# A change to a kernel

A Trainium2 kernel in raw Bass. Each change is traced through the code before it is run; then its result is given, and at the end why.

## The inputs

From the reference program:

~~~python
kernel_name = 'mk_conv_attn_hybrid_d2_conv_nhwc128_cf4e64'
~~~

The reference program's inputs, by name, type and shape:

~~~text
x: float32 [8, 56, 56, 128]
L0_conv_w_in: float32 [128, 128]
L0_conv_b_in: float32 [128]
L0_conv_dw_w: float32 [128, 1, 3, 3]
L0_conv_dw_b: float32 [128]
L0_conv_bn_g: float32 [128]
L0_conv_bn_b: float32 [128]
L0_conv_bn_m: float32 [128]
L0_conv_bn_v: float32 [128]
L0_conv_w_off: float32 [128, 72]
L0_conv_b_off: float32 [72]
L0_conv_w_msk: float32 [128, 36]
L0_conv_b_msk: float32 [36]
L0_conv_w_out: float32 [128, 128]
L0_conv_b_out: float32 [128]
L0_conv_ln1_g: float32 [128]
L0_conv_ln1_b: float32 [128]
L0_conv_w_fc1: float32 [128, 512]
L0_conv_b_fc1: float32 [512]
L0_conv_w_fc2: float32 [512, 128]
L0_conv_b_fc2: float32 [128]
L0_conv_ln2_g: float32 [128]
L0_conv_ln2_b: float32 [128]
L0_conv_gamma1: float32 [128]
L0_conv_gamma2: float32 [128]
L1_attn_W1: float32 [256, 16]
L1_attn_b1: float32 [16]
L1_attn_w2: float32 [16, 1]
L1_attn_b2: float32 [1]
L1_ffn_gate_w: float32 [64, 128]
L1_ffn_gate_b: float32 [64]
L1_ffn_weight1: float32 [64, 129, 512]
L1_ffn_weight2: float32 [64, 513, 128]
~~~

## The kernel

This version passes the check below. Parts that the changes do not touch are left out, as marked.

~~~python
import concourse.bass as bass
from concourse import mybir
from contextlib import ExitStack
F32 = mybir.dt.float32
I32 = mybir.dt.int32
U32 = mybir.dt.uint32
ALU = mybir.AluOpType
ACT = mybir.ActivationFunctionType
AX_X = mybir.AxisListType.X
AX_XY = mybir.AxisListType.XY
P = 128
C = 128
H = W = 56
S = H * W
GROUPS, CG, TAPS = 4, 32, 9
HP = H + 2
PATCHES = HP * HP
NPATCH = (PATCHES + P - 1) // P
SUB = 64
NSUB = S // SUB
SAMPLES = GROUPS // 2 * TAPS
BAND_ROWS = 8
BAND = BAND_ROWS * W
NBAND = H // BAND_ROWS
BAND_SUBS = BAND // SUB
PARAMS = GROUPS // 2 * TAPS * 3
NBLK = (S + P - 1) // P
A = 16
ROWS8 = P // A
CHUNK = 1024
E = 64
K_TOP = 8
HID = 512
EPS = 1e-5
GATHER_SLOTS = 4
PIECE = 3
X1_SLOTS = 10
TANH_COLUMNS = 10240
PLACES = 4
FLOOR_MAGIC = 8388608.0
RSQRT_MAGIC = 1597463007.0 - 2.0 ** 30 - 2.0 ** 22
def blk_rows(k):
    return min(P, S - k * P)
def patch_rows(i):
    return min(P, PATCHES - i * P)
def chunks_of(k):
    tiles = k + 1
    n = -(-tiles * P // CHUNK)
    cuts = [tiles * i // n for i in range(n + 1)]
    return [list(range(cuts[i], cuts[i + 1])) for i in range(n)]
def chunk_width(tiles):
    return sum(blk_rows(j) for j in tiles)
EARLY = 5
FRONT = 10072
class Views:
    def __init__(self, tensor, at=0):
        self.tensor, self.at = tensor, at
    def take(self, size):
        self.at += size
        return self.tensor[:, self.at - size:self.at]
def key_column(odd, k):
    return (EARLY * P + S) - k * P - blk_rows(k) if odd else k * P
def value_place(odd, k):
    return NBLK + EARLY - 1 - k if odd else k
def x1_place(odd, k):
    return ((NBLK if odd else 0) + k) % X1_SLOTS
def column_in_chunk(odd, tiles, j):
    return key_column(odd, j) - key_column(odd, tiles[-1] if odd else tiles[0])
ROW_T = 28
ROW_P = S // ROW_T
TURNS = ROW_T // 4
PER = 4
STEPS = E // PER
LATE_SLOTS = 4
SLOTS_AT = (19600, 15504, 11408, 7312)
ROUTE_AT = (2.0, 5.0, 8.0, 11.0)
EXPERT_GAP = .2
COMBINE_GAP = 1.0
LOW = -3.0e38
CUT = 448
CHUNK_INDEX = {}
UNIT_INDEX = {}
GROUP_INDEX = {}
QUAD_INDEX = {}
def group_units(k, place):
    cols = blk_rows(k) // 32
    return [place * cols + col for col in range(cols)]
for _k in range(NBLK):
    for _c, _tiles in enumerate(chunks_of(_k)):
        CHUNK_INDEX[_k, _c] = len(CHUNK_INDEX)
        for _s in range(blk_rows(_k) // ROWS8):
            UNIT_INDEX[_k, _c, _s] = len(UNIT_INDEX)
        for _p in range(PLACES):
            GROUP_INDEX[_k, _c, _p] = len(GROUP_INDEX)
        for _p in range(-(-len(_tiles) // 4)):
            QUAD_INDEX[_k, _c, _p] = len(QUAD_INDEX)
CHUNKS, UNITS, QUADS = len(CHUNK_INDEX), len(UNIT_INDEX), len(QUAD_INDEX)
GROUPS_SCORED = len(GROUP_INDEX)
def group_of(k, c, s):
    return k, c, s // (blk_rows(k) // 32)
UNIT_GROUP = [GROUP_INDEX[group_of(*u)] for u in UNIT_INDEX]
def tanh_ring():
    places, at = [], 0
    for k, c, s in UNIT_INDEX:
        w = chunk_width(chunks_of(k)[c])
        at = 0 if at + w > TANH_COLUMNS else at
        places.append((at, at + w))
        at += w
    return places
TANH_AT = tanh_ring()
def tanh_before(i):
    lo, hi = TANH_AT[i]
    for j in range(i - 1, i - UNITS - 1, -1):
        a, b = TANH_AT[j % UNITS]
        if a < hi and lo < b:
            return j
TANH_BEFORE = [tanh_before(i) for i in range(UNITS)]
SLOT_OF = [0, 1, 2, 3] * 10 + [0, 1, 2] * 3
def gather_slot(t):
    return SLOT_OF[t]
SLOT_USES = [sum(gather_slot(t) == b for t in range(NSUB)) for b in range(GATHER_SLOTS)]
def slot_use(t):
    return sum(gather_slot(u) == gather_slot(t) for u in range(t))
def last_user(t):
    for u in range(t - 1, t - NSUB - 1, -1):
        if gather_slot(u % NSUB) == gather_slot(t):
            return u
DUE_BLOCKS = 24.6
EARLY_BANKS = 4
CHAIN_URGENT = 2.262
SAMPLE_URGENT = 1.269
READY = 0.714
SHARE = (1.689, 8.934, 34.382)
CHAIN_BEGIN = 0.625
HANDOFF = 0.1
TENSOR_HANDOFF = 0.1
STRETCH = {"pe": 1.323, "act": 1.066, "dve": 0.991}
DMA_US = 2.3
TABLE_US = 1.3
GATHER_US = 1.25
HANDOFFS = {"sp": DMA_US, "pool": DMA_US, "pe": TENSOR_HANDOFF}
CHAIN = ("turn", "mix", "turn_mid", "hidden", "mlp_out", "turn_norm", "keys")
CHAIN_AT = (.0, .1, .27, .37, .5, .75, .85)
LATE_SIDE = ("u_turn", "u_pool", "u_last", "e_hid", "e_turn", "e_out", "c_mix")
LATE_SP = ("u_in", "u_out", "u_tokens", "w_in", "w_out", "e_store", "c_expert", "c_in", "c_x", "c_store", "w2_in", "l_in",
           "l_w", "l_store", "l_save")
SIDE = ("image_in", "project_in", "patches", "conv", "offsets", "route", "logits") + LATE_SIDE
SIDE_READER = {"conv": "act"}
FIRST = ("image_in", "project_in", "patches")
LASTS = {
    ("pe", "image_in"): .7, ("pe", "project_in"): 1.9, ("pe", "patches"): .7, ("pe", "conv"): 9.0, ("pe", "offsets"): 1.8,
    ("pe", "turn"): .35, ("pe", "mix"): .9, ("pe", "turn_mid"): .35, ("pe", "hidden"): 1.9, ("pe", "mlp_out"): 1.4,
    ("pe", "turn_norm"): .35, ("pe", "keys"): .9, ("pe", "route"): .35, ("pe", "logits"): .45,
    ("dve", "image_in"): .7, ("dve", "project_in"): .7, ("dve", "patches"): .8, ("dve", "offsets"): 4.7, ("dve", "weights"): 3.0,
    ("dve", "weigh"): 3.2, ("dve", "sample"): 2.7, ("dve", "turn"): .35, ("dve", "mix"): 3.9, ("dve", "turn_mid"): .35, ("dve", "mlp_out"): 3.9, ("dve", "norm"): 3.2,
    ("dve", "turn_norm"): .35, ("dve", "keys"): 1.1, ("dve", "mask"): .35, ("dve", "finish"): 1.1, ("dve", "norm2"): 2.9, ("dve", "route"): .4, ("dve", "logits"): .4,
    ("act", "conv"): .6, ("act", "offsets"): .3, ("act", "hidden"): 1.3,
    ("dve", "u_max"): 3.5, ("dve", "u_match"): 3.5, ("dve", "u_differ"): 4.2, ("act", "u_exp"): 2.9, ("dve", "u_mul"): 4.5,
    ("pe", "u_turn"): .9, ("dve", "u_turn"): .7, ("pe", "u_pool"): 2.0, ("dve", "u_pool"): .4,
    ("pe", "u_last"): .4, ("dve", "u_last"): .5,
    ("pe", "e_hid"): 1.8, ("dve", "e_hid"): .7, ("pe", "e_turn"): .9, ("dve", "e_turn"): .4, ("act", "e_gelu"): 1.9,
# ... lines 162 to 169 left out
def lasts(engine, step):
    what = step[0]
    if (engine, what) in LASTS:
# ... lines 173 to 175 left out
    if engine == "pool":
        return SAMPLES * GATHER_US
    tiles = chunks_of(step[1])[step[2]]
    w = chunk_width(tiles)
# ... lines 180 to 230 left out
    def at(age, engine, what, *place):
        return age, engine, (what, *place)
    def before(engine, what, i, count, ring=1):
        return at(0, engine, what, i - ring) if i >= ring else at(1, engine, what, count - 1)
# ... lines 235 to 322 left out
    for engine, step in list(out):
        if (engine, step[0]) in kinds:
            out[engine, step].append((0, engine, kinds[engine, step[0]]))
        kinds[engine, step[0]] = step
    for engine, step in list(out):
# ... lines 328 to 330 left out
def simulate(need, due, todo, earlier=(), early=(), stretch={}):
# ... lines 332 to 341 left out
    def add(n, engine, step):
        ready[engine].append((due(n, step), n, step))
    def begin(n, engine, step, at, end):
        nonlocal serial
        events.append((end, serial, "free", engine, n, step))
        events.append((end + HANDOFFS.get(engine, HANDOFF), serial + 1, "done", engine, n, step))
        serial += 2
    known = set(todo)
    for n, engine, step, at in earlier:
# ... lines 351 to 357 left out
    for n, engine, step in todo:
        before = {(n - age, e, s) for age, e, s in need.get((n, engine, step), need[engine, step])} & known
# ... lines 360 to 408 left out
def in_order(times):
    out = {}
    for (n, e, step), _ in sorted(times.items(), key=lambda x: (x[1], x[0][0])):
        out.setdefault(e, []).append((n, step))
    return out
def list_schedule(images=20):
    due, need = due_times(), needs()
    def due_of(n, step):
        return n * DUE_BLOCKS + due[step]
    times = simulate(need, due_of, [(n, e, s) for n in range(images) for e, s in need], stretch=STRETCH)
    for m in range(3, images - 3):
        start = times[m, "dve", ("sample", 0)]
        period = times[m + 1, "dve", ("sample", 0)] - start
        if all(abs(times[m + 1, e, s] - times[m, e, s] - period) < 1e-6 for e, s in need):
            return {(e, s): times[m, e, s] - start for e, s in need}, period
    raise ValueError("the images do not follow each other alike")
def late_steps(units):
    out, due = {}, {}
    def at(engine, what, *place):
        return 0, engine, (what, *place)
    def put(when, engine, step, *before):
        out[engine, step] = list(before)
        due[step] = when
# ... lines 432 to 522 left out
    for engine in ("pe", "dve", "act", "sp"):
# ... lines 524 to 535 left out
    def due_of(n, step):
        if step[0] in SIDE and (n, step) not in read:
            return 4 * DUE_BLOCKS
        if n == 0 and step[0] in FIRST:
            return FIRST.index(step[0]) - 2 * DUE_BLOCKS
        return n * DUE_BLOCKS + due[step]
# ... lines 542 to 546 left out
def last_order(schedule, images):
    times, period = schedule
    late, late_due = late_steps(units_of(images))
    due, need = {**due_times(), **late_due}, {**needs(), **late}
    def due_of(n, step):
        return n * DUE_BLOCKS + due[step]
    at = [(n, e, s, (n - (images - 1)) * period + t) for (e, s), t in times.items() for n in (images - 2, images - 1)]
    todo = [x[:3] for x in at if x[3] >= 0] + [(images - 1, e, s) for e, s in late]
    return in_order(simulate(need, due_of, todo, [x for x in at if x[3] < 0]))
def units_of(images):
    whole = list(range(images - 1))
    return [whole[i:i + 2] for i in range(0, len(whole), 2)]
def order_of(engine, schedule):
    times, period = schedule
    out = []
    for (e, step), t in times.items():
        if e == engine:
            age = int(t // period)
            if not -1 <= age <= 1:
                raise ValueError("a step is too far from its image")
            out.append((t - age * period, age, step))
    out.sort()
    return [(age, step) for _, age, step in out]
class Line:
    def __init__(self, sem, per_image, step=1):
        self.sem, self.per_image, self.step = sem, per_image, step
    @property
    def lead(self):
        return self.per_image * self.step
    def after(self, image, i):
        return image * self.lead + (self.lead + (i + 1) * self.step)
    def free(self, image, i, ring):
        return self.after(image, i - ring if i >= ring or self.per_image % ring == 0 else -1)
def network(nc, io, x2_d, xln2_d, logits_d, patches_d, chosen_d, expert_d, out, images):
    with ExitStack() as ctx:
        def sb(name, shape, dt=F32):
            return ctx.enter_context(nc.sbuf_tensor(name, shape, dt))
        def ps(name, shape):
            return ctx.enter_context(nc.psum_tensor(name, shape, F32))
        def sem(name):
            return ctx.enter_context(nc.semaphore(name))
        ident = sb("ident", [P, P])
        earlier = sb("earlier", [P, P])
        score_w = sb("score_w", [P, 4, 32])
        grid = sb("grid", [P, BAND_SUBS, 2 * SAMPLES])
        base_index = sb("base_index", [P, SAMPLES])
        chan = sb("chan", [P, 6])
        dw = sb("dw", [P, TAPS])
        early = sb("early", [P, TAPS * C + 2 + C + 2 * PARAMS + PARAMS])
        views = Views(early)
        taps = views.take(TAPS * C).rearrange("p (t c) -> p t c", c=C)
        bn = views.take(2)
        w_in = views.take(C)
        w_par = views.take(2 * PARAMS).rearrange("p (h c) -> p h c", h=2)
        b_par = views.take(PARAMS)
        w_out = sb("w_out", [P, C])
        w_fc1 = sb("w_fc1", [C, HID])
        w_fc2 = sb("w_fc2", [P, HID // P, C])
        rows = sb("rows", [P, 2 * C])
        biased = sb("biased", [P, C])
        b_hid = sb("b_hid", [P, HID // P])
        affine = sb("affine", [P, 6, C])
        w_key = sb("w_key", [C, ROWS8, A])
        w_q = sb("w_q", [C, ROWS8, A])
        own_row = sb("own_row", [P, P])
        spread = sb("spread", [P, P])
        tiny = sb("tiny", [P, 3])
        gate_w = sb("gate_w", [C, E])
        gate_b = sb("gate_b", [E, 1])
        pool_mem = sb("pool_mem", [P, FRONT + NBAND * BAND_SUBS * SAMPLES * 5 + GATHER_SLOTS * SAMPLES * 4 * CG])
        views = Views(pool_mem)
        x_band = views.take(2 * 4 * C)[:112].rearrange("p (b q c) -> p b q c", b=2, q=4)
        x_pad = views.take(HP * HP).rearrange("p (a b) -> p a b", b=HP)
        xp_flat = views.take(PATCHES + HP + 2)
        patch = views.take(2 * 4 * C).rearrange("p (b g c k) -> p b g c k", b=2, g=GROUPS, k=4)
        h_band = views.take(BAND)
        xy = views.take(BAND_SUBS * SAMPLES * 2).rearrange("p (t s a) -> p t s a", s=SAMPLES, a=2)
        cell = views.take(BAND_SUBS * SAMPLES * 2).rearrange("p (t s a) -> p t s a", s=SAMPLES, a=2)
        flat = views.take(BAND_SUBS * SAMPLES).rearrange("p (t s) -> p t s", s=SAMPLES)
        mask = views.take(BAND_SUBS * SAMPLES).rearrange("p (t s) -> p t s", s=SAMPLES)
        upper, lower = cell[:, :, :, 0], cell[:, :, :, 1]
        stat = views.take(BAND_SUBS * 2)
        assert views.at <= FRONT
        views.at = FRONT
        index = views.take(NBAND * BAND_SUBS * SAMPLES).bitcast(I32).rearrange("p (g a) -> p g a", g=NBAND)
        corner_w = views.take(NBAND * BAND_SUBS * SAMPLES * 4).rearrange("p (g t a) -> p g t a", g=NBAND, t=BAND_SUBS)
        gathered = views.take(GATHER_SLOTS * SAMPLES * 4 * CG).rearrange("p (b a) -> p b a", b=GATHER_SLOTS)
        y = sb("y", [P, 2, 2, 2 * CG])
        x_tok = sb("x_tok", [P, 2, C])
        mid = sb("mid", [P, C])
        hid = sb("hid", [P, HID // P, P])
        x1 = sb("x1", [P, X1_SLOTS, C])
        ln_a = sb("ln_a", [P, C])
        ln_b = sb("ln_b", [P, C])
        chainT = sb("chainT", [P, P])
        bst = sb("bst", [P, 6])
        mv = sb("mv", [P, 2])
        rstd = sb("rstd", [P, 1])
        newton = sb("newton", [P, 2])
        key_rep = sb("key_rep", [P, EARLY * P + S])
        query = sb("query", [P, NBLK * A])
        values = sb("values", [P, NBLK + EARLY, C + 1])
        tanh = sb("tanh", [P, TANH_COLUMNS])
        expo = sb("expo", [P, 2, CHUNK])
        expoT = sb("expoT", [P, 2, 4, P])
        den = sb("den", [P, 2])
        x2 = sb("x2", [P, 2, C])
        xln2 = sb("xln2", [P, 2, C])
        xln2T = sb("xln2T", [C, P])
        logit = sb("logit", [E, 2, P])
        late = Views(early)
        pooled = late.take(E * images).rearrange("p (e n) -> p e n", n=images)
        bias1 = late.take(E * (HID // P)).rearrange("p (e c) -> p e c", e=E)
        bias2 = late.take(C)
        acc = late.take(C)
        top = late.take(K_TOP)
        neg = late.take(1)
        total = late.take(2)
        late = Views(pool_mem)
        score = late.take(S)
        chosen = late.take(S)
        chosenT = late.take(2 * 4 * P)[:ROW_P].rearrange("p (b z r) -> p b z r", b=2, z=4)
        tokens = late.take(2 * 2 * 4 * C)[:ROW_P].rearrange("p (b h z c) -> p b h z c", b=2, h=2, z=4)
        assert late.at <= FRONT
        late = Views(pool_mem)
        w12 = late.take(3 * PER * HID).rearrange("p (b e h) -> p b e h", b=3, e=PER)
        act1 = late.take(2 * HID).rearrange("p (b h) -> p b h", b=2)
        pre = late.take((HID // P) * E * images).rearrange("p (c e n) -> p c e n", c=HID // P, e=E)
        outs = late.take(C)
        assert late.at <= FRONT
        late = Views(pool_mem)
        expert = late.take(images * C).rearrange("p (n c) -> p n c", n=images)
        picked = late.take(S)
        resid = late.take(4 * 4 * C)[:ROW_P].rearrange("p (b c) -> p b c", b=4)
        assert late.at <= FRONT
        slots = [pool_mem[:, at:at + 2 * PER * HID].rearrange("p (w e h) -> p w e h", w=2, e=PER)
                 for at in SLOTS_AT]
        tanh_flat = tanh[:]
        score7 = tanh_flat[:E, 0:S]
        chosen7 = tanh_flat[:E, S:2 * S]
        chosenT7 = tanh_flat[:ROW_P, 2 * S:2 * S + ROW_T * E].rearrange("p (t e) -> p t e", e=E)
        tokens7 = key_rep[:ROW_P, :ROW_T * C].rearrange("p (t c) -> p t c", c=C)
        resid7 = values[:].rearrange("p a b -> p (a b)")[:ROW_P, :ROW_T * C]
        expo_flat = expo[:].rearrange("p a b -> p (a b)")
        act7 = expo_flat[:, 0:2 * HID].rearrange("p (b h) -> p b h", b=2)
        pre7 = expoT[:].rearrange("p b z r -> p (b z r)")[:, 0:(HID // P) * E].rearrange("p (c e n) -> p c e n", e=E, n=1)
        outs7 = hid[:, 0:2]
        expert7 = x_tok[:E, 0]
        score_ps = ps("score_ps", [P, 2, CHUNK])
        turn_ps = ps("turn_ps", [P, 4, P])
        value_ps = ps("value_ps", [P, 512])
        chain_ps = ps("chain_ps", [P, 512])
        side_ps = ps("side_ps", [P, 512])
        flat_bank = [turn_ps[:].rearrange("p a b -> p (a b)"), chain_ps[:]]
        hid_bank = [score_ps[:, 0, :512], score_ps[:, 0, 512:]]
        turned_bank = [score_ps[:, 1, :512], score_ps[:, 1, 512:]]
        pool_bank, flip_bank = value_ps[:], chain_ps[:]
        out_bank = turned_bank
        mix_bank = [score_ps[:, 0, :512], score_ps[:, 0, 512:], score_ps[:, 1, :512], score_ps[:, 1, 512:]]
        consts_in = sem("consts_in")
        consts_ready = sem("consts_ready")
        prologue_go = sem("prologue_go")
        pool_step = sem("pool_step")
        pe_step = sem("pe_step")
        x_band_in = [Line(sem(f"x_band_in{i}"), (NBAND + 1 - i) // 2, 16) for i in range(2)]
        patches_out = [Line(sem(f"patches_out{i}"), (NPATCH + 1 - i) // 2, 16) for i in range(2)]
        x_tok_in = [Line(sem(f"x_tok_in{i}"), (NBLK + 1 - i) // 2, 16) for i in range(2)]
        block_out = [Line(sem(f"block_out{i}"), (NBLK + 1 - i) // 2, 48) for i in range(2)]
        gather_done = [sem(f"gather_done{i}") for i in range(GATHER_SLOTS)]
        def line(name, per_image):
            return Line(sem(name), per_image)
        band_turned = line("band_turned", NBAND)
        band_copied = line("band_copied", NBAND)
        in_projected = line("in_projected", NBAND)
        in_copied = line("in_copied", NBAND)
        patch_turned = line("patch_turned", NPATCH)
        patch_ready = line("patch_ready", NPATCH)
        conv_done = line("conv_done", NBAND)
        h_ready = line("h_ready", NBAND)
        params_done = line("params_done", NBAND)
        index_ready = line("index_ready", NBAND)
        mask_shifted = line("mask_shifted", NBAND)
        mask_exp = line("mask_exp", NBAND)
        sampled = line("sampled", NSUB)
        y_turned = line("y_turned", NBLK)
        y_copied = line("y_copied", NBLK)
        mixed = line("mixed", NBLK)
        mid_ready = line("mid_ready", NBLK)
        mid_turned = line("mid_turned", NBLK)
        mid_copied = line("mid_copied", NBLK)
        hid_done = line("hid_done", NBLK)
        gelu_done = line("gelu_done", NBLK)
        mlp_done = line("mlp_done", NBLK)
        norm_ready = line("norm_ready", NBLK)
        norm_turned = line("norm_turned", NBLK)
        norm_copied = line("norm_copied", NBLK)
        keys_done = line("keys_done", NBLK)
        keys_copied = line("keys_copied", NBLK)
        tanh_done = line("tanh_done", UNITS)
        scored = line("scored", GROUPS_SCORED)
        exp_done = line("exp_done", CHUNKS)
        masked = line("masked", NBLK)
        exp_turned = line("exp_turned", QUADS)
        exp_copied = line("exp_copied", QUADS)
        quad_used = line("quad_used", QUADS)
        x2_ready = line("x2_ready", NBLK)
        ln2_ready = line("ln2_ready", NBLK)
        ln2_turned = line("ln2_turned", NBLK)
        ln2_copied = line("ln2_copied", NBLK)
        logits_done = line("logits_done", NBLK)
        logits_copied = line("logits_copied", NBLK)
        side_read = sem("side_read")
        early_read = sem("early_read")
        early_out = [sem(f"early_out{i}") for i in range(EARLY_BANKS)]
        early_patch = gathered[:, 0, :EARLY_BANKS * 4 * C].rearrange("p (b g c k) -> p b g c k", b=EARLY_BANKS, g=GROUPS, k=4)
        units = units_of(images)
        late_in = sem("late_in")
        front_over = sem("front_over")
        score_in = sem("score_in")
        tokens_in = [sem(f"tokens_in{i}") for i in range(2)]
        chosen_out = sem("chosen_out")
        differ_ready = sem("differ_ready")
        prob_ready = sem("prob_ready")
        chosen_ready = sem("chosen_ready")
        chosen_turned = sem("chosen_turned")
        chosen_copied = sem("chosen_copied")
        quad_pooled = sem("quad_pooled")
        quad_added = sem("quad_added")
        pool_turned = sem("pool_turned")
        pooled_ready = sem("pooled_ready")
        w_in_late = [sem(f"w_in_late{i}") for i in range(3)]
        e_hidden = sem("e_hidden")
        e_copied = sem("e_copied")
        e_turned = sem("e_turned")
        e_biased = sem("e_biased")
        e_act = sem("e_act")
        e_outed = sem("e_outed")
        e_ready = sem("e_ready")
        e_stored = sem("e_stored")
        expert_in = sem("expert_in")
        expert_ready = sem("expert_ready")
        picked_in = [sem(f"picked_in{i}") for i in range(2)]
        resid_in = [sem(f"resid_in{i}") for i in range(4)]
        c_mixed = sem("c_mixed")
        c_added = sem("c_added")
        c_stored = [sem(f"c_stored{i}") for i in range(4)]
        last_in = sem("last_in")
        last_tokens = sem("last_tokens")
        last_resid = sem("last_resid")
        last_top = sem("last_top")
        last_prob = sem("last_prob")
        last_chosen = sem("last_chosen")
        last_turned = sem("last_turned")
        last_copied = sem("last_copied")
        last_pooled = sem("last_pooled")
        last_acc = sem("last_acc")
        last_flip = sem("last_flip")
        last_ready = sem("last_ready")
        last_w = [sem(f"last_w{i}") for i in range(LATE_SLOTS)]
        last_hid = sem("last_hid")
        last_hid_copied = sem("last_hid_copied")
        last_hid_turned = sem("last_hid_turned")
        last_biased = sem("last_biased")
        last_act = sem("last_act")
        last_out = sem("last_out")
        last_out_copied = sem("last_out_copied")
        last_stored = [sem(f"last_stored{i}") for i in range(2)]
        last_expert = sem("last_expert")
        last_mixed = sem("last_mixed")
        last_added = sem("last_added")
        image_out = sem("image_out")
        schedule = list_schedule()
        side_uses_of = {age: sum(a == age and step[0] in SIDE and step[0] != "conv"
                                 for a, step in order_of("pe", schedule)) for age in (-1, 0, 1)}
        last_conv_of_period = [(age, step[1]) for age, step in order_of("pe", schedule) if step[0] == "conv"][-1]
        block = ctx.enter_context(nc.Block())
        firsts, lasts_ = first_order(schedule), last_order(schedule, images)
        early_steps = [step for n, step in firsts["pe"] if n == 0 and step[0] in FIRST]
        early_reads = [step for n, step in firsts["dve"] if n == 0 and step[0] in FIRST]
        early_bank = [score_ps[:, b // 2, b % 2 * 512:b % 2 * 512 + 512] for b in range(EARLY_BANKS)]
        def is_early(n):
            return isinstance(n, int) and n == 0
        def side_bank(n, step):
            return early_bank[early_steps.index(step) % EARLY_BANKS] if is_early(n) else side_ps[:]
        def early_outs(b):
            return 16 * ((NPATCH + EARLY_BANKS - 1 - b) // EARLY_BANKS)
        def walk(engine, name, task, begin=lambda n: None):
            def period(n, odd):
                begin(n)
                for age, step in order_of(name, schedule):
                    task(n - age, odd if age == 0 else not odd, step)
# ... lines 838 to 986 left out
            def load_first(s, first, done):
                sp.dma_start(first, io["weight1"][s * PER:(s + 1) * PER, :C, :].rearrange("e p h -> p e h")).then_inc(done, 16)
            def load_second(s, second, done):
                sp.dma_start(second, io["weight2"][s * PER:(s + 1) * PER, :HID, :]
                             .rearrange("e (p c) o -> p e (c o)", c=HID // P)).then_inc(done, 16)
            def load_experts(s, first, second, done):
                load_first(s, first, done)
                load_second(s, second, done)
# ... lines 995 to 999 left out
        def _(pool):
            def gathers(n, odd):
# ... lines 1002 to 1009 left out
                for t in range(NSUB):
                    g, tt = divmod(t, BAND_SUBS)
                    b = gather_slot(t)
                    if tt == 0:
                        pool.wait_ge(index_ready.sem, index_ready.after(n, g))
                        nc.gpsimd.sem_inc(pool_step, 1)
                    pool.wait_ge(sampled.sem, sampled.after(n, last_user(t)))
                    nc.gpsimd.sem_inc(pool_step, 1)
                    for j in range(SAMPLES):
                        at = tt * SAMPLES + j
                        pool.indirect_dma_start(
                            gathered[:, b, j * 4 * CG:(j + 1) * 4 * CG], None, patches_flat[int(odd)],
# ... lines 1022 to 1031 left out
        def _(dve):
            v = nc.vector
            def settle():
                return v.drain()
# ... lines 1036 to 1048 left out
            v.tensor_scalar(score_w[:], score_w[:], tiny[:, 1:2], None, ALU.mult)
            v.tensor_tensor(grid[:], grid[:], b_par[:, None, 0:2 * SAMPLES].to_broadcast([P, BAND_SUBS, 2 * SAMPLES]),
                            ALU.add)
            for s in (0, 3):
                v.tensor_tensor(affine[:, s], affine[:, s], affine[:, s + 2], ALU.mult)
                v.tensor_tensor(affine[:, s + 1], affine[:, s + 1], affine[:, s + 2], ALU.mult)
            v.tensor_tensor(bn[:, 1:2], chan[:, 1:2], chan[:, 4:5], ALU.subtract)
            settle()
            def rsqrt(src, r):
                v.tensor_scalar(newton[:r, 0:1], src, EPS, -0.5, ALU.add, ALU.mult)
                settle()
                v.tensor_scalar(rstd[:r].bitcast(I32), newton[:r, 0:1].bitcast(I32), -0.5, RSQRT_MAGIC, ALU.mult, ALU.add)
                settle()
                for _ in range(3):
                    v.scalar_tensor_tensor(newton[:r, 1:2], rstd[:r], rstd[:r], newton[:r, 0:1], ALU.mult, ALU.mult)
                    settle()
                    v.scalar_tensor_tensor(rstd[:r], newton[:r, 1:2], 1.5, rstd[:r], ALU.add, ALU.mult)
                    settle()
            def moments(src, r):
                v.bn_stats(bst[:r], src)
                settle()
                v.bn_aggr(mv[:r], bst[:r])
                settle()
                rsqrt(mv[:r, 1:2], r)
            rsqrt(chan[:, 5:6], P)
            v.tensor_tensor(bn[:, 0:1], rstd[:], chan[:, 2:3], ALU.mult)
            settle()
            v.scalar_tensor_tensor(bn[:, 1:2], bn[:, 1:2], bn[:, 0:1], chan[:, 3:4], ALU.mult, ALU.add)
            settle().then_inc(consts_ready, 1)
            def wait(ln, image, i):
                dve.wait_ge(ln.sem, ln.after(image, i))
            def add_norm(src, out, residual, s, r):
                v.tensor_tensor(biased[:r], src, rows[:r, s // 3 * C:(s // 3 + 1) * C], ALU.add)
                settle()
                moments(biased[:r], r)
                v.scalar_tensor_tensor(ln_a[:r], biased[:r], mv[:r, 0:1], affine[:r, s], ALU.subtract, ALU.mult)
                v.tensor_tensor(ln_b[:r], residual, affine[:r, s + 1], ALU.add)
                settle()
            def task(n, odd, name):
                what, i = (*name, 0)[:2]
                b = i % 2
                if what == "image_in":
                    rs = slice(1 + i * BAND_ROWS, 1 + (i + 1) * BAND_ROWS)
                    wait(band_turned, n, i)
                    wait(conv_done, n, -1)
                    v.tensor_copy(x_pad[:, rs, 1:W + 1], side_bank(n, name)[:, :BAND].rearrange("p (a b) -> p a b", b=W))\
                        .then_inc(band_copied.sem, 1)
                    settle().then_inc(early_read if is_early(n) else side_read, 1)
                elif what == "project_in":
                    rs = slice(1 + i * BAND_ROWS, 1 + (i + 1) * BAND_ROWS)
                    wait(in_projected, n, i)
                    wait(patch_turned, n, -1)
                    v.tensor_scalar(xp_flat[:, :PATCHES].rearrange("p (a b) -> p a b", b=HP)[:, rs, 1:W + 1], side_bank(n, name)[:, :BAND].rearrange("p (a b) -> p a b", b=W),
                                    chan[:, 0:1], None, ALU.add)\
                        .then_inc(in_copied.sem, 1)
                    settle().then_inc(early_read if is_early(n) else side_read, 1)
                elif what == "patches":
                    wait(patch_turned, n, i)
                    if is_early(n):
                        if i >= EARLY_BANKS:
                            dve.wait_ge(early_out[i % EARLY_BANKS], 16 * (i // EARLY_BANKS))
                        to = early_patch[:, i % EARLY_BANKS]
                    else:
                        dve.wait_ge(patches_out[b].sem, patches_out[b].after(n, i // 2 - 1))
                        to = patch[:, b]
                    v.tensor_copy(to[:patch_rows(i)].rearrange("p g c k -> p (g c) k"),
                                  side_bank(n, name)[:patch_rows(i)].rearrange("p (k a) -> p a k", k=4))\
                        .then_inc(patch_ready.sem, 1)
                    settle().then_inc(early_read if is_early(n) else side_read, 1)
                elif what == "offsets":
                    wait(params_done, n, i)
                    par = side_ps[:, :BAND_SUBS * PARAMS].rearrange("p (t c) -> p t c", c=PARAMS)
                    xyf = xy[:].rearrange("p t s a -> p t (s a)")
                    v.tensor_tensor(xyf, par[:, :, :2 * SAMPLES], grid[:], ALU.add)
                    v.tensor_tensor(mask[:], par[:, :, 2 * SAMPLES:],
                                    b_par[:, None, 2 * SAMPLES:].to_broadcast([P, BAND_SUBS, SAMPLES]), ALU.add)
                    settle().then_inc(side_read, 1)
                    mask9 = mask[:].rearrange("p t (g s) -> p (t g) s", s=TAPS)
                    v.tensor_reduce(stat[:], mask9, AX_X, ALU.max)
                    if i:
                        v.tensor_scalar(xy[:, :, :, 1], xy[:, :, :, 1], float(BAND_ROWS * i), None, ALU.add)
                    settle()
                    v.tensor_tensor(mask9, mask9, stat[:].unsqueeze(2).to_broadcast([P, BAND_SUBS * 2, TAPS]),
                                    ALU.subtract)
                    v.tensor_scalar(xy[:], xy[:], float(HP - 1), 0.0, ALU.min, ALU.max)
                    settle().then_inc(mask_shifted.sem, 1)
                    v.tensor_scalar(cell[:], xy[:], FLOOR_MAGIC, FLOOR_MAGIC, ALU.add, ALU.subtract)
                    settle()
                    above = corner_w[:, i, :, :2 * SAMPLES].rearrange("p t (s a) -> p t s a", a=2)
                    v.tensor_tensor(above, cell[:], xy[:], ALU.is_gt)
                    settle()
                    v.tensor_tensor(cell[:], cell[:], above, ALU.subtract)
                    settle()
                    v.tensor_tensor(xy[:], xy[:], cell[:], ALU.subtract)
                    v.scalar_tensor_tensor(flat[:], cell[:, :, :, 1], float(HP), cell[:, :, :, 0], ALU.mult, ALU.add)
                    settle()
                    v.scalar_tensor_tensor(index[:, i].rearrange("p (t s) -> p t s", s=SAMPLES), flat[:],
                                           float(GROUPS), base_index[:, None, :].to_broadcast([P, BAND_SUBS, SAMPLES]),
                                           ALU.mult, ALU.add)
                    settle().then_inc(index_ready.sem, 1)
                elif what == "weights":
                    wait(mask_exp, n, i)
                    mask9 = mask[:].rearrange("p t (g s) -> p (t g) s", s=TAPS)
                    v.tensor_reduce(stat[:], mask9, AX_X, ALU.add)
                    settle()
                    v.reciprocal(stat[:], stat[:])
                    settle()
                    v.tensor_tensor(mask9, mask9, stat[:].unsqueeze(2).to_broadcast([P, BAND_SUBS * 2, TAPS]), ALU.mult)
                    settle()
                    cw = corner_w[:, i].rearrange("p t (s k) -> p t s k", k=4)
                    v.tensor_tensor(lower, mask[:], xy[:, :, :, 1], ALU.mult)
                    settle()
                    v.tensor_tensor(upper, mask[:], lower, ALU.subtract)
                    v.tensor_tensor(cw[:, :, :, 3], lower, xy[:, :, :, 0], ALU.mult)
                    settle()
                    v.tensor_tensor(cw[:, :, :, 1], upper, xy[:, :, :, 0], ALU.mult)
                    v.tensor_tensor(cw[:, :, :, 2], lower, cw[:, :, :, 3], ALU.subtract)
                    settle()
                    v.tensor_tensor(cw[:, :, :, 0], upper, cw[:, :, :, 1], ALU.subtract)
                    settle()
                    if isinstance(n, int) and n == images - 1 and i == NBAND - 1:
                        v.sem_inc(front_over, 1)
                elif what == "weigh":
                    slot = gather_slot(i)
                    g, tt = divmod(i, BAND_SUBS)
                    each = 16 * SAMPLES
                    dve.wait_ge(gather_done[slot], n * (SLOT_USES[slot] * each) + (slot_use(i) + 1) * each)
                    product = gathered[:, slot].rearrange("p (j c k) -> p j c k", c=CG, k=4)
                    weight = corner_w[:, g, tt].rearrange("p (j k) -> p j k", k=4)
                    for lo in range(0, SAMPLES, PIECE):
                        part = product[:, lo:lo + PIECE]
                        v.tensor_tensor(part, part, weight[:, lo:lo + PIECE].unsqueeze(2)
                                        .to_broadcast([P, PIECE, CG, 4]), ALU.mult)
                    settle()
                elif what == "sample":
                    if isinstance(n, int) and n == images - 1 and i == 0 and (n, ("weights", NBAND - 1)) not in lasts_["dve"]:
                        v.sem_inc(front_over, 1)
                    dve.wait_ge(y_turned.sem, y_turned.free(n, i // 2, 2))
                    product = gathered[:, gather_slot(i)].rearrange("p (j c k) -> p j c k", c=CG, k=4)
                    v.tensor_reduce(y[:, i // 2 % 2, b].rearrange("p (g c) -> p g c", c=CG),
                                    product.rearrange("p (g t) c k -> p g c t k", g=2), AX_XY, ALU.add)\
                        .then_inc(sampled.sem, 1)
                elif what == "turn":
                    wait(y_turned, n, i)
                    wait(mixed, n, i - 1)
                    v.tensor_copy(chainT[:], chain_ps[:, :P]).then_inc(y_copied.sem, 1)
                elif what == "mix":
                    r = blk_rows(i)
                    wait(mixed, n, i)
                    dve.wait_ge(x_tok_in[b].sem, x_tok_in[b].after(n, i // 2))
                    wait(mid_turned, n, i - 1)
                    add_norm(chain_ps[:r, :C], mid, x_tok[:r, b], 0, r)
                    v.scalar_tensor_tensor(mid[:r], ln_a[:r], rstd[:r], ln_b[:r], ALU.mult, ALU.add)\
                        .then_inc(mid_ready.sem, 1)
                elif what == "turn_mid":
                    r = blk_rows(i)
                    wait(mid_turned, n, i)
                    wait(hid_done, n, i - 1)
                    v.tensor_copy(chainT[:, :r], chain_ps[:, :r]).then_inc(mid_copied.sem, 1)
                elif what == "mlp_out":
                    r = blk_rows(i)
                    wait(mlp_done, n, i)
                    add_norm(chain_ps[:r, :C], x1, mid[:r], 3, r)
                    v.scalar_tensor_tensor(x1[:r, x1_place(odd, i)], ln_a[:r], rstd[:r], ln_b[:r], ALU.mult, ALU.add)
                    settle()
                elif what == "norm":
                    r = blk_rows(i)
                    wait(quad_used, n, last_use(QUAD_INDEX, i))
                    moments(x1[:r, x1_place(odd, i)], r)
                    v.tensor_scalar(values[:r, value_place(odd, i), :C], x1[:r, x1_place(odd, i)], mv[:r, 0:1], rstd[:r], ALU.subtract, ALU.mult)\
                        .then_inc(norm_ready.sem, 1)
                elif what == "turn_norm":
                    r = blk_rows(i)
                    wait(norm_turned, n, i)
                    wait(keys_done, n, i - 1)
                    v.tensor_copy(chainT[:, :r], chain_ps[:, :r]).then_inc(norm_copied.sem, 1)
                elif what == "keys":
                    r = blk_rows(i)
                    wait(keys_done, n, i)
                    wait(tanh_done, n, last_use(UNIT_INDEX, i))
                    at = key_column(odd, i)
                    v.tensor_copy(key_rep[:, at:at + r], chain_ps[:, :r])
                    v.scalar_tensor_tensor(spread[:, :r], chain_ps[:, P:P + r], tiny[:, 0:1], own_row[:, :r], ALU.add, ALU.mult)
                    settle()
                    v.tensor_reduce(query[:, i * A:i * A + r // ROWS8], spread[:, :r].rearrange("p (g q) -> p g q", q=ROWS8),
                                    AX_X, ALU.add)
                    settle().then_inc(keys_copied.sem, 1)
                elif what == "mask":
                    r = blk_rows(i)
                    c = len(chunks_of(i)) - 1
                    ci, at = CHUNK_INDEX[i, c], column_in_chunk(odd, chunks_of(i)[c], i)
                    wait(exp_done, n, ci)
                    diagonal = expo[:r, ci % 2, at:at + r]
                    v.tensor_tensor(diagonal, diagonal, earlier[:r, :r], ALU.mult).then_inc(masked.sem, 1)
                elif what == "values":
                    k, c, q = name[1:]
                    r = blk_rows(k)
                    quad = chunks_of(k)[c][4 * q:4 * q + 4]
                    if quad:
                        pi = QUAD_INDEX[k, c, q]
                        wait(exp_turned, n, pi)
                        dve.wait_ge(quad_used.sem, quad_used.free(n, pi, 2))
                        for z, rows_ in column_runs(quad):
                            last = v.tensor_copy(expoT[:rows_, pi % 2, z[0]:z[1], :r],
                                                 turn_ps[:rows_, z[0]:z[1], :r])
                        if len(column_runs(quad)) > 1:
                            last = settle()
                        last.then_inc(exp_copied.sem, 1)
                elif what == "finish":
                    r = blk_rows(i)
                    wait(quad_used, n, QUAD_INDEX[i, len(chunks_of(i)) - 1, -(-len(chunks_of(i)[-1]) // 4) - 1])
                    dve.wait_ge(block_out[b].sem, block_out[b].after(n, i // 2 - 1))
                    v.tensor_scalar(den[:r, 0:1], value_ps[:r, C:C + 1], 1e-10, None, ALU.add)
                    settle()
                    v.reciprocal(den[:r, 1:2], den[:r, 0:1])
                    settle()
                    v.scalar_tensor_tensor(x2[:r, b], value_ps[:r, :C], den[:r, 1:2], x1[:r, x1_place(odd, i)],
                                           ALU.mult, ALU.add)
                    settle().then_inc(x2_ready.sem, 1)
                elif what == "norm2":
                    r = blk_rows(i)
                    wait(ln2_turned, n, i - 1)
                    moments(x2[:r, b], r)
                    v.tensor_scalar(xln2[:r, b], x2[:r, b], mv[:r, 0:1], rstd[:r], ALU.subtract, ALU.mult)\
                        .then_inc(ln2_ready.sem, 1)
                elif what == "route":
                    r = blk_rows(i)
                    wait(ln2_turned, n, i)
                    wait(logits_done, n, i - 1)
                    v.tensor_copy(xln2T[:, :r], side_ps[:, :r])\
                        .then_inc(ln2_copied.sem, 1)
                    settle().then_inc(side_read, 1)
                elif what == "logits":
                    r = blk_rows(i)
                    wait(logits_done, n, i)
                    v.tensor_scalar(logit[:, b, :r], side_ps[:E, :r], gate_b[:], None, ALU.add)\
                        .then_inc(logits_copied.sem, 1)
                    settle().then_inc(side_read, 1)
                else:
                    late_task(name)
            def late_task(name):
                what, i = (*name, 0)[:2]
                if what == "u_max":
                    r = E * len(units[i])
                    dve.wait_ge(score_in, 16 * (i + 1))
                    v.max(top[:r], score[:r])
                    settle()
                    v.tensor_scalar(neg[:r], top[:r, 0:1], -1.0, None, ALU.mult)
                elif what == "u_match":
                    r = E * len(units[i])
                    if i:
                        dve.wait_ge(chosen_turned, TURNS * i)
                        dve.wait_ge(chosen_out, 16 * i)
                    v.match_replace(chosen[:r], top[:r], score[:r], LOW)
# ... lines 1303 to 1430 left out
            def add_bias(to, bank, s, of):
                part = slice(s * PER, (s + 1) * PER)
                v.tensor_tensor(to[:, :, part], bank.rearrange("p (c e r) -> p c e r", c=HID // P, e=PER)[:, :, :, of],
                                bias1[:, part].rearrange("p e c -> p c e").unsqueeze(3)
                                .to_broadcast([P, HID // P, PER, of.stop - of.start]), ALU.add)
# ... lines 1436 to 1441 left out
            def wait(ln, image, i):
                act.wait_ge(ln.sem, ln.after(image, i))
# ... lines 1444 to 1501 left out
        def _(pe):
# ... lines 1503 to 1511 left out
            def wait(ln, image, i):
                pe.wait_ge(ln.sem, ln.after(image, i))
            def side_free():
                if last_conv:
                    wait(h_ready, *last_conv.pop())
                if side_uses or not (isinstance(earlier_uses[-1], int) and earlier_uses[-1] == 0):
                    pe.wait_ge(side_read, earlier_uses[-1] + len(side_uses))
                side_uses.append(1)
            def bank_free(n, step):
                if not is_early(n):
                    side_free()
                    return side_ps[:]
                at = early_steps.index(step)
                if at >= EARLY_BANKS:
                    pe.wait_ge(early_read, early_reads.index(early_steps[at - EARLY_BANKS]) + 1)
                return early_bank[at % EARLY_BANKS]
            def turn(out, src, r, cols=P):
                if r < P or cols < P:
                    nc.tensor.sem_inc(pe_step, 1)
                return mm(out, src, ident[:r, :r], is_transpose=True, start=True, stop=True)
            def task(n, odd, name):
# ... lines 1533 to 1630 left out
                elif what == "values":
# ... lines 1632 to 1647 left out
                    if q > 0:
# ... lines 1649 to 1652 left out
                        for z, j in enumerate(tiles[4 * q - 4:4 * q]):
                            wj = blk_rows(j)
                            last = mm(value_ps[:r, :C + 1], expoT[:wj, pi % 2, z, :r], values[:wj, value_place(odd, j)],
                                      start=j == 0, stop=j == k)
                        last.then_inc(quad_used.sem, 1)
# ... lines 1658 to 1671 left out
            def begin(n):
                side_uses.clear()
                last_conv.clear()
                if isinstance(n, int) and n == 0:
                    earlier_uses.append(len(early_steps))
                else:
                    earlier_uses.append(n * sum(side_uses_of.values()) + (side_uses_of[-1] - side_uses_of[1]))
                    age, i = last_conv_of_period
                    last_conv.append((n - 1 - age, i))
            def expert_hidden(bank, first, s):
                for e in range(PER):
                    done = mm(bank[32 * e:32 * e + images, :], pooled[:, s * PER + e], first[:, e], start=True, stop=True)
                return done
            def expert_out(bank, second, act_, s, rows_):
                for c in range(HID // P):
                    for e in range(PER):
                        done = mm(bank[32 * e:32 * e + rows_, :C], act_[:, c, s * PER + e], second[:, e, c * C:(c + 1) * C],
                                  start=c == 0, stop=c == HID // P - 1)
                return done
# ... lines 1691 to 1783 left out
def last_use(index, i):
    if i < EARLY:
        return max(at for (k, *_), at in index.items() if k == i) - len(index)
    return -1
def row_group(k, s):
    cols = blk_rows(k) // 32
    return 4 * (s % cols) + s // cols
def last_quad_of_chunk(ci):
    k, c = [kc for kc, i in CHUNK_INDEX.items() if i == ci % CHUNKS][0]
    return QUAD_INDEX[k, c, -(-len(chunks_of(k)[c]) // 4) - 1] - (QUADS if ci < 0 else 0)
def column_runs(quad):
    whole = sum(blk_rows(j) == P for j in quad)
    runs = [((0, whole), P)] if whole else []
    return runs + [((z, z + 1), blk_rows(quad[z])) for z in range(whole, len(quad))]
def layout(inputs):
    import numpy as np
    def f(name):
        return np.asarray(inputs[name], dtype=np.float32)
    half, pos = np.divmod(np.arange(P), SUB)
    place = np.arange(BAND_SUBS)[None, :] * SUB + pos[:, None]
    tap = np.arange(SAMPLES) % TAPS
    grid = np.zeros((P, BAND_SUBS, SAMPLES, 2), np.float32)
    grid[..., 0] = (place % W)[..., None] + tap // 3
    grid[..., 1] = (place // W)[..., None] + tap % 3
    base = (2 * half[:, None] + np.arange(SAMPLES)[None, :] // TAPS).astype(np.float32)
    score_place = np.zeros((P, 4, 32), np.float32)
    for r in range(4):
        for q in range(ROWS8):
            score_place[q * A:(q + 1) * A, r, 8 * r + q] = 1.0
    off = f("L0_conv_w_off").reshape(C, 2, 2 * SAMPLES)
    msk = f("L0_conv_w_msk").reshape(C, 2, SAMPLES)
    b_par = np.concatenate([f("L0_conv_b_off").reshape(2, -1), f("L0_conv_b_msk").reshape(2, -1)], 1)
    chan = ["b_in", "dw_b", "bn_g", "bn_b", "bn_m", "bn_v"]
    affine = ["ln1_g", "ln1_b", "gamma1", "ln2_g", "ln2_b", "gamma2"]
    w1 = f("L1_attn_W1")
    arrays = {
# ... lines 1820 to 1822 left out
        "score_place": score_place,
        "grid": grid.reshape(P, BAND_SUBS, 2 * SAMPLES),
        "base_index": base,
        "chan": np.stack([f("L0_conv_" + n) for n in chan], 1),
# ... lines 1827 to 1833 left out
        "rows": np.tile(np.concatenate([f("L0_conv_b_out"), f("L0_conv_b_fc2")])[None], (P, 1)),
        "b_hid": f("L0_conv_b_fc1").reshape(HID // P, P).T,
        "affine": np.tile(np.stack([f("L0_conv_" + n) for n in affine])[None], (P, 1, 1)),
        "w_key": np.tile(w1[C:, None, :], (1, ROWS8, 1)),
        "w_q": np.tile(w1[:C, None, :], (1, ROWS8, 1)),
        "own_row": (np.arange(P)[:, None] // A == np.arange(P)[None, :] % ROWS8).astype(np.float32),
        "tiny": np.stack([np.tile(f("L1_attn_b1"), ROWS8), np.tile(f("L1_attn_w2")[:, 0], ROWS8),
                          np.tile(f("L1_attn_b2"), P)], 1),
# ... lines 1842 to 1847 left out
def program(nc, io, out, images):
    x2_d = nc.dram_tensor("x2_d", [images * S, C], F32, kind="Internal").ap()
    xln2_d = nc.dram_tensor("xln2_d", [images * S, C], F32, kind="Internal").ap()
    logits_d = nc.dram_tensor("logits_d", [images * E, S], F32, kind="Internal").ap()
    chosen_d = nc.dram_tensor("chosen_d", [(images - 1) * E, S], F32, kind="Internal").ap()
    patches_d = [nc.dram_tensor(f"patches_{parity}", [PATCHES, GROUPS * 4 * CG], F32, kind="Internal").ap()
                 for parity in ("even", "odd")]
    expert_d = nc.dram_tensor("expert_d", [E, images, C], F32, kind="Internal").ap()
    network(nc, io, x2_d, xln2_d, logits_d, patches_d, chosen_d, expert_d, out, images)
def kernel(**inputs):
    import numpy as np
    import concourse.bacc as bacc
    from concourse.bass_utils import run_bass_kernel_spmd as run
    images = inputs["x"].shape[0]
    arrays = layout(inputs)
    nc = bacc.Bacc("TRN2", target_bir_lowering=False, num_devices=1, dynamic_dma_scratch_size=8192)
    io = {k: nc.dram_tensor(f"in_{k}", a.shape, F32, kind="ExternalInput").ap() for k, a in arrays.items()}
    out = nc.dram_tensor("out_x", (images * S, C), F32, kind="ExternalOutput").ap()
    program(nc, io, out, images)
    r = run(nc, [{f"in_{k}": a for k, a in arrays.items()}], core_ids=[0])
    return np.asarray(r.results[0]["out_x"]).reshape(inputs["x"].shape)
~~~

## The check

Each version is built for the chip and then run in the instruction-level simulator with its race detector on. The run must end, and the outputs must be finite and agree with the reference within bounds. A version can fail by a data race, a semaphore race, a deadlock, NaN or inf, wrong values, a read of memory that it has not written, or a refusal by the build. The simulator fills memory that was never written with NaN and refuses most reads of bytes that still belong to an earlier tile.

## Change 1, to the kernel above

~~~diff
--- before.py
+++ after.py
@@ -697,6 +697,7 @@
         value_ps = ps("value_ps", [P, 512])
         chain_ps = ps("chain_ps", [P, 512])
         side_ps = ps("side_ps", [P, 512])
+        weight_ps = value_ps[:, 160:]
         flat_bank = [turn_ps[:].rearrange("p a b -> p (a b)"), chain_ps[:]]
         hid_bank = [score_ps[:, 0, :512], score_ps[:, 0, 512:]]
         turned_bank = [score_ps[:, 1, :512], score_ps[:, 1, 512:]]
@@ -1174,7 +1175,9 @@
                     each = 16 * SAMPLES
                     dve.wait_ge(gather_done[slot], n * (SLOT_USES[slot] * each) + (slot_use(i) + 1) * each)
                     product = gathered[:, slot].rearrange("p (j c k) -> p j c k", c=CG, k=4)
-                    weight = corner_w[:, g, tt].rearrange("p (j k) -> p j k", k=4)
+                    v.tensor_copy(weight_ps[:, :4 * SAMPLES], corner_w[:, g, tt])
+                    settle()
+                    weight = weight_ps[:, :4 * SAMPLES].rearrange("p (j k) -> p j k", k=4)
                     for lo in range(0, SAMPLES, PIECE):
                         part = product[:, lo:lo + PIECE]
                         v.tensor_tensor(part, part, weight[:, lo:lo + PIECE].unsqueeze(2)
~~~

### Trace

1. Diff inventory.
 - Hunk 1 adds the name `weight_ps = value_ps[:, 160:]`: columns 160..511 of the tensor `value_ps`, [P, 512] fp32. No allocation is added.
 - Hunk 2, in the DVE step `weigh`: a `tensor_copy` of `corner_w[:, g, tt]` (72 fp32) into `weight_ps[:, :4 * SAMPLES]`, a `settle()`, and `weight` now viewing those PSUM columns. The six `tensor_tensor` multiplies (18 samples, PIECE 3) read it. No semaphore is touched.

2. Shapes and bytes. SAMPLES = 4 // 2 * 9 = 18, so 4 * SAMPLES = 72. The copy fills `value_ps` columns 160..231, bytes 640..927 of a 2048-byte bank, within the 352 columns of the view. `"p (j k) -> p j k"` gives [128, 18, 4]; `weight[:, lo:lo + 3].unsqueeze(2)` broadcasts to [128, 3, 32, 4] as before. Space is unchanged: score_ps takes 4 banks and turn, value, chain and side take one each, 8 in all.

3. Operand legality. VectorE may write fp32 to PSUM and read it; each multiply has one PSUM tensor input (`weight`) and one SBUF input (`part`), within the limit of one PSUM tensor input. Output goes to SBUF. All start at partition 0. Nothing here gives the build a reason to refuse.

4. Is the copied data written before it is read? `corner_w` is filled by `weights` and closed by its `settle()`; `weigh` read the same bytes from it before. The new copy is followed by `settle()`, a DVE drain, before the first multiply. The next `weigh` overwrites the 72 columns only after the final `settle()` of the previous one. On the DVE alone the values are right.

5. Do TensorE matmuls overwrite the same columns in the steady state? The PE `values` step writes `value_ps[:r, :C + 1]`, columns 0..128. Columns 160..231 are disjoint from it. Could a `start=True` damage the copied weights? It clears has_written bits, not data, and DVE writes do not change the bits, so the accumulating sums also stay intact. By address alone there is no overlap.

6. By bank the answer differs. `value_ps` is exactly one 2 KiB bank, so columns 0..128 and 160..231 share it on all four quadrants. The Trainium skill's PSUM page states that TensorE writing while VectorE reads or writes one bank and quadrant is a collision, even at disjoint columns, and that ordering must go by bank. Question: does anything order `weigh` against the PE `values` matmuls?

7. Waits in `weigh`: only `dve.wait_ge(gather_done[slot], ...)`, with i = 0 waiting for 288 in slot 0 at image 0. That count comes from the Pool queue's gathers, which depend on `index_ready` and `sampled`, not on value matmuls. No wait on `quad_used` precedes the new copy inside the step.

8. Could waits in earlier DVE steps cover it? DVE `values` does `wait(exp_turned, n, pi)` and `quad_used.free(n, pi, 2)`, then increments `exp_copied`. For pi = 10 its `quad_used` wait asks only for the matmuls of quad 8 (pi - 2). Quad 10 may be unfinished as the DVE moves on; it is released by this very step. Block k = 24 has 25 tiles in 4 chunks (6, 6, 6, 7), so 8 quads, most of them followed by no `finish`. `finish` waits for the block's last quad, but only 25 of those exist per image.

9. The reverse direction: could the PE be held until `weigh` ends? The printed value matmuls consume `expoT` and end in `last.then_inc(quad_used.sem, 1)`. Their own wait lines are partly left out, yet those lines predate this change and none could name the new access. A matmul released by `exp_copied` of quad 10 needs nothing from a `weigh` that follows it on the DVE queue. Weigh 0, a middle one such as 24, and 48 all take this form; 49 per image are interleaved with the attention steps by `order_of`. Exact placement depends on left-out scheduler lines, but all 49 falling clear of every outstanding quad is implausible.

10. Remaining place: `pool_bank` is also `value_ps[:]`, used by the late pooling while the last image may still be weighed. Those writes could reach columns 160..231 themselves; the deciding lines are left out. It would be a second unordered pair of the same kind.

11. Weighing up. Shapes, legality, values and drains hold. The finding is the VectorE write and six reads in the bank into which TensorE accumulates, with no semaphore between them. No added wait means no deadlock, and no semaphore changed means no semaphore race. The forecast is a PSUM bank conflict reported by the race detector before outputs are compared.

Verdict before the run: it fails with a data race (chance of passing: 4 in 100).

### Result

The version failed with a data race.

~~~text
PsumBankConflict: PSUM bank conflict (core 0): DVE WRITE(value_ps) and the earlier PE WRITE(value_ps) both use PSUM bank 5, partitions 0-31, and nothing orders them: the earlier instruction is PE instruction #368 and engine DVE is only synchronized with PE instructions through #366.
Prior Instruction I-44607 :  PE Matmult wait:S[x2_ready]>=25 out=[dt.float32@value_ps_set:[[512, 128], [1, 129]]] in=[dt.float32@values_set:[[3870, 128], [1, 129]], dt.float32@expoT_set:[[1024, 128], [1, 128]]] start_tensor_calc=True stop_tensor_calc=True tile_size=(128, 128) tile_position=(0, 0)  update:S[quad_used]++1
Current Instruction I-14618 : DVE TensorCopy wait:S[gather_done1]>=576 out=[dt.float32@value_ps_set+160:[[512, 128], [1, 72]]] in=[dt.float32@pool_mem_set+11314:[[23698, 128], [1, 72]]] 
~~~

## Trying a fix

Step 6 found this fault: PE's `values_set`/`expoT_set` matmul #368 and DVE's `weigh` copy share `value_ps`, bank 5, with DVE synchronized only through #366. Repair: use `chain_ps` between DVE `keys` and PE `turn`, which likely waits for `sampled`; schedule each pair of weighs after the preceding `keys`.

~~~diff
--- before.py
+++ after.py
@@ -325,4 +325,6 @@
             out[engine, step].append((0, engine, kinds[engine, step[0]]))
         kinds[engine, step[0]] = step
+        if engine == "dve" and step[0] == "weigh" and step[1] % 2 == 0:
+            out[engine, step].append((0 if step[1] else 1, "dve", ("keys", (step[1] // 2 - 1) % NBLK)))
     for engine, step in list(out):
         if kinds[engine, step[0]] != step and all(e != engine or s[0] != step[0] for _, e, s in out[engine, step]):
@@ -698,5 +700,5 @@
         chain_ps = ps("chain_ps", [P, 512])
         side_ps = ps("side_ps", [P, 512])
-        weight_ps = value_ps[:, 160:]
+        weight_ps = chain_ps[:, 160:]
         flat_bank = [turn_ps[:].rearrange("p a b -> p (a b)"), chain_ps[:]]
         hid_bank = [score_ps[:, 0, :512], score_ps[:, 0, 512:]]
~~~

DVE `keys` waits for `keys_done`, so the block's earlier matmuls in `chain_ps` are over; the next PE `turn` likely waits for both samples, which follow their weighs on DVE. The new need keeps the pair in that window. No space or count changes. The risk is the generated order: `list_schedule` may find no steady period, or a left-out use of `chain_ps` may fall inside the window. A pass is more likely than not. Chance of passing: 72 in 100.

The patched version passed the check.

The run confirms that the two hunks together pass; the patched version was not run on a chip. The patch cures the fault and keeps the copy. It gives up weighing a block ahead of the previous block's `keys`. The wait of PE `turn` and the absence of another `chain_ps` use in that window were guesses at left-out lines. The scheduling hunk was not tested alone.

## Why change 1 failed

The rule comes from the message and the Trainium skill's PSUM page: two engines that use one bank and quadrant must be ordered, even at disjoint columns. Before the change `weigh` read `corner_w` from SBUF and wrote `gathered` there, so it shared no bank with TensorE.

On a chip an actual overlap raises an error, and the page measured colliding VectorE writes as mostly dropped, which would corrupt the weights. Whether this pair overlaps there is not run.

The trace in hindsight. The forecast was right. Step 6 decided it by judging the bank rather than the columns, step 7 found no `quad_used` wait inside `weigh`, and step 8 found that the `quad_used` waits of earlier DVE steps leave recent matmuls uncovered; these hold. Step 8 used quad 10 as its example; the reported matmul sets both start and stop, so by the printed `start=j==0, stop=j==k` it is the single quad of block 0. Step 9 left exact placement to unprinted scheduling and called clear placement "implausible"; the message settles that doubt for a `weigh` after a matmul. The reverse direction, which step 9 asked about, is not reported: a wait on the count of a later DVE step covers a `weigh` without naming it, so that the left-out waits predate the change does not rule such cover out. Step 10's clash with late pooling rested on left-out lines and remains unsettled; in the patched version `weigh` does not touch `value_ps`, so that pair cannot arise.

To carry over. When a change parks scratch data in unused columns of a PSUM tensor, check that every access is ordered against other engines using that bank and quadrant; disjoint columns do not suffice.
